# A change to a kernel

A Trainium2 kernel in raw Bass. Each change is traced through the code before it is run; then its result is given, and at the end why.

## The inputs

From the reference program:

~~~python
kernel_name = 'mk_seq_preln_d1_jaxref_r2_e58ca8'
~~~

The reference program's inputs, by name, type and shape:

~~~text
L0_attn_x: float32 [16, 1024, 512]
L0_attn_A_log: float32 [512, 16]
L0_attn_D: float32 [512]
L0_attn_x_proj_w: float32 [96, 512]
L0_attn_dt_proj_w: float32 [512, 64]
L0_attn_dt_proj_b: float32 [512]
L0_ffn_attention_mask: float32 [4, 1, 2048, 2048]
L0_ffn_position_ids: int32 [4, 2048]
L0_ffn_router_w: float32 [512, 1]
L0_ffn_router_b: float32 [1]
L0_ffn_wq: float32 [512, 512]
L0_ffn_wk: float32 [512, 512]
L0_ffn_wv: float32 [512, 512]
L0_ffn_wo: float32 [512, 512]
L0_ffn_w1: float32 [512, 2048]
L0_ffn_w2: float32 [2048, 512]
L0_ffn_ln1: float32 [512]
L0_ffn_ln2: float32 [512]
~~~

## The kernel

This version passes the check below. Parts that the changes do not touch are left out, as marked.

~~~python
from contextlib import ExitStack
import numpy as np
import concourse.bass as bass
from concourse import mybir
ALU = mybir.AluOpType
ACT = mybir.ActivationFunctionType
F32 = mybir.dt.float32
BF16 = mybir.dt.bfloat16
I32 = mybir.dt.int32
U32 = mybir.dt.uint32
AX = mybir.AxisListType
P = 128
EPS = 1e-5
B, L, D, N, R = 16, 1024, 512, 16, 64
CH = 32
# ... lines 16 to 19 left out
TC = L // P
KD = D // P
HALF = 512
# ... lines 23 to 58 left out
def scan_phase(nc, semaphores, x, A_log, w_xproj, w_dt, dt_b, D_col, router_w, router_b, ident_c, nsum_c, bc_dram,
               x1_dram, w_dram, out, nb_run=B):
    with ExitStack() as ctx:
        def sb(name, shape, dt=F32):
            return ctx.enter_context(nc.sbuf_tensor(name, shape, dt))
        def ps(name, shape, dt=F32):
            return ctx.enter_context(nc.psum_tensor(name, shape, dt))
        def sem(name):
            return semaphores.enter_context(nc.semaphore(name))
# ... lines 68 to 71 left out
        ident = sb("ident", [P, P])
# ... lines 73 to 109 left out
        out_done = [sem("out_done_a"), sem("out_done_b")]
# ... lines 111 to 156 left out
        def has(b, least):
            return not isinstance(b, int) or b >= least
        def batches(eng, body):
            body(0, 0)
            if nb_run > 2:
                with eng.Fori(1, nb_run - 2, 2) as i:
                    body(i, 1)
                    body(i + 1, 0)
            body(nb_run - 1, 1)
        def is_last(b):
            return isinstance(b, int) and b == nb_run - 1
        block = ctx.enter_context(nc.Block())
        @block.sync
        def _(sp):
            HT = TC // 2
            def load_x(b, par, h):
                if has(b, 2):
                    sp.wait_ge(out_done[h], b * 16 - 16)
                sp.dma_start(xr[:, par, h * HT:(h + 1) * HT],
                             x[b].rearrange("(t p) d -> p t d", p=P)[:, h * HT:(h + 1) * HT])\
                    .then_inc(x_in[par][h], 16)
            def store_x1(b, par):
                sp.wait_ge(y_added, b * CHUNKS + CHUNKS)
                sp.dma_start(x1_dram[b].rearrange("(t p) d -> p t d", p=P), xr[:, par]).then_inc(x1_out, 16)
            def store_out(b, par, h):
                sp.wait_ge(out_made, b * TC + (h + 1) * HT)
                sp.dma_start(out[b].rearrange("(t p) d -> p t d", p=P)[:, h * HT:(h + 1) * HT],
                             xr[:, par, h * HT:(h + 1) * HT]).then_inc(out_done[h], 16)
            def repeat(b, c):
                k, r = c // NT, CH * (c % NT)
                if r == 0:
                    sp.wait_ge(dx_made[k], b + 1)
                    sp.sem_inc(repeating, 1)
                if has(b, 1) or c >= 2:
                    sp.wait_ge(dx_ready, b * CHUNKS + c - 1)
                    if c >= 2 and c - 2 in OWN_AT:
                        sp.sem_inc(repeating, 1)
                        sp.wait_ge(pool_input, pool_inputs(b, c - 2))
                    elif c < 2 and c - 2 + CHUNKS in OWN_AT:
                        sp.sem_inc(repeating, 1)
                        sp.wait_ge(pool_input, pool_inputs(b - 1, c - 2 + CHUNKS))
                for n in range(NT):
                    sp.dma_start(dxr[n * CH:(n + 1) * CH, c % 2], dxT[r:r + CH, k]).then_inc(dx_rep[c % 2], 16)
                if has(b, 1) or c >= 2:
                    sp.wait_ge(decay_ready, tile(b, c - 1, 0))
                for n in range(NT):
                    sp.dma_start(delr[n * CH:(n + 1) * CH, c % 2], delT[r:r + CH, k]).then_inc(del_rep[c % 2], 16)
            def store_bc(b):
                sp.wait_ge(aux_emptied, b * NUSE + TC + 2)
                sp.sem_inc(repeating, 1)
                if has(b, 1):
                    for s in b_in + c_in:
                        sp.wait_ge(s, b * 16 * NT)
                sp.dma_start(bc_dram, xpT[R:R + 2 * N]).then_inc(bc_out, 16)
            def spread(b, g, which):
                if g == 0 and which == 0:
                    sp.wait_ge(bc_out, b * 16 + 16)
                    sp.sem_inc(repeating, 1)
                if has(b, 1):
                    if which == 0 and g == OWN and CHUNKS - 1 in OWN_AT:
                        sp.wait_ge(pool_input, pool_inputs(b - 1, CHUNKS - 1))
                    elif which == 0:
                        sp.wait_ge(inp_ready, inputs(b - 1, CHUNKS - 1, g) + 1)
                    else:
                        sp.wait_ge(ch_ready, tile(b - 1, CHUNKS - 1, g) + 1)
                row = which * N + g * NT
                for n in range(NT):
                    sp.dma_start((bmat, cmat)[which][n * CH:(n + 1) * CH, g],
                                 bc_dram[row + n:row + n + 1].to_broadcast([CH, L]))\
# ... lines 226 to 228 left out
            for dst, src in ((ident[:], ident_c), (nsum[:], nsum_c), (xproj[:], w_xproj), (dtw[:], w_dt),
                             (dtb[:], dt_b), (dcol[:], D_col), (a_neg[:], A_log), (rw[:], router_w),
                             (rb[:], router_b)):
                sp.dma_start(dst, src).then_inc(consts_in, 16)
# ... lines 233 to 239 left out
            def body(b, par):
                final = is_last(b)
                for c in range(CHUNKS):
# ... lines 243 to 249 left out
                    if has(b, 1):
                        if c == 0:
                            store_x1(b - 1, 1 - par)
                        if c in STORE_LOAD:
                            store_out(b - 1, 1 - par, STORE_LOAD.index(c))
                    if final:
                        continue
                    if c in STORE_LOAD:
                        load_x(b + 1, 1 - par, STORE_LOAD.index(c))
                    if c == COPY_PROJ[1][0] + 1:
                        store_bc(b + 1)
                    if c == CHUNKS - 2:
                        for g in range(GROUPS):
                            spread(b + 1, g, 0)
                    if c == CHUNKS - 1:
                        for g in range(2, GROUPS):
# ... lines 266 to 281 stand in the diff
                u = USE[key]
                if has(b, 1) or u > 0:
                    pe.wait_ge(aux_emptied, b * NUSE + u)
            def turn_xhat(b, t):
                aux_free(b, ("xhat", t))
                pe.wait_ge(xh_ready, b * TC + t + 1)
                for k in range(KD):
                    last = pe.transpose(aux[:, k * P:(k + 1) * P], xh[:, t % 2, k * P:(k + 1) * P], ident[:])
                last.then_inc(aux_full, 1)
            def project(b, par, h, ks=range(KD)):
                if 0 in ks:
                    aux_free(b, ("proj", h))
                for k in ks:
                    last = pe.matmul(aux[0:R + 2 * N, :], xproj[:, k, :],
                                     xhT[:, xhat_slot(k, par)[0], xhat_slot(k, par)[1], h * HALF:(h + 1) * HALF],
                                     start=(k == 0), stop=(k == KD - 1))
                if KD - 1 in ks:
                    last.then_inc(aux_full, 1)
# ... lines 300 to 305 left out
            def sum_states(b, par, c, g):
# ... lines 307 to 316 left out
                for q in range(4):
                    last = pe.matmul(ps_y[q * CH:(q + 1) * CH, 0:2 * P], nsum[:],
                                     ch[:, g, q * 2 * P:(q + 1) * 2 * P],
                                     start=False, stop=(g == GROUPS - 1))
                last.then_inc(ch_summed, 1)
            def turn_y(b, par, c):
                pe.wait_ge(ysb_ready, b * CHUNKS + c + 1)
                for t in range(2):
                    out_t = ps_y[:, (2 + t) * P:(3 + t) * P]
                    x_t = xr[:, par, :, c * CH:(c + 1) * CH].rearrange("p (q t) d -> p t q d", t=2)[:, t]
                    pe.matmul(out_t, ysb[:, t * P:(t + 1) * P], ident[:], start=True, stop=False)
                    last = pe.matmul(out_t.rearrange("p (q d) -> p q d", q=4), ident[:], x_t, start=False, stop=True)
                last.then_inc(yt_ready, 1)
# ... lines 330 to 364 left out
            turn_y(nb_run - 1, 1, CHUNKS - 1)
            pe.wait_ge(wcol_ready, nb_run)
            pe.wait_ge(aux_emptied, nb_run * NUSE)
            pe.transpose(aux[0:nb_run * TC, 0:P], wcol[:, 0:nb_run * TC], ident[:]).then_inc(wt_ready, 1)
        @block.scalar
        def _(act):
# ... lines 371 to 428 left out
            def sums(b, par, steps, norm, m, chain_act):
                n = b * LN_ACT
                for i in steps:
# ... lines 432 to 445 left out
            def ln1_sums(b, par, steps):
                if 0 in steps:
# ... lines 448 to 451 left out
                sums(b, par, steps, 0, m1, ln1_act)
                if 16 in steps:
                    rstd(b, ln1_act, r1, m1)
            def ln2_sums(b, par, steps):
                if 0 in steps:
# ... lines 457 to 460 left out
                sums(b, par, steps, 1, m2, ln2_act)
                if 16 in steps:
# ... lines 463 to 588 left out
            last = nb_run - 1
            copy_y(last, CHUNKS - 1)
            copy_x1(last, 1, CHUNKS - 1)
            copy_rw(last, nb_run * NUSE)
            ln2_sums(last, 1, range(17))
            for t in range(TC):
                make_out(last, 1, t)
        @block.vector
        def _(dve):
# ... lines 598 to 605 left out
            def scan(b, c, g):
# ... lines 607 to 613 left out
                nc.vector.tensor_tensor_scan(hid[:, g, :], decay[:, g % 2, :], inp[:, g, :],
                                             0.0, ALU.mult, ALU.add).then_inc(hid_ready, 1)
            def router(b, par, h):
# ... lines 617 to 621 left out
                for t in range(4 * h, 4 * h + 4):
                    if has(b, 1) or t > 0:
                        dve.wait_ge(router_sum, b * TC + t)
                    nc.vector.scalar_tensor_tensor(junk[:], xr[:, par, t, :], m2[:, 1, t:t + 1], aux[:],
                                                   ALU.add, ALU.mult, accum_out=r2[:, 8, t:t + 1])\
# ... lines 627 to 629 left out
            for k in range(KD):
                nc.vector.tensor_scalar(dskip[:, k, :], ident[:], dcol[:, k:k + 1], None, ALU.mult)\
# ... lines 632 to 650 left out
            last = nb_run - 1
            for h in range(2):
                router(last, 1, h)
            dve.wait_ge(wt_ready, 1)
            nc.vector.tensor_copy(wrow[0:nb_run * TC], aux[0:nb_run * TC, 0:P]).then_inc(wrow_ready, 1)
        @block.gpsimd
        def _(pool):
            def newton(b, m, r, chain, chain_act, per):
# ... lines 659 to 665 left out
                nc.gpsimd.tensor_scalar(r[:, 3, :], r[:, 5, :], -0.5, 1.5, ALU.mult, ALU.add).then_inc(chain, 1)
# ... lines 667 to 674 left out
            def ln2_finish(b):
# ... lines 676 to 679 left out
                nc.gpsimd.tensor_scalar(r2[:, 7, :], r2[:, 4, :], 1.0, None, ALU.add).then_inc(ln2, 1)
            def route(b):
# ... lines 682 to 685 left out
                nc.gpsimd.tensor_tensor(wcol[:, bass.ds(b * TC, TC)], r2[:, 3, :], rb[:].to_broadcast([P, TC]),
                                        ALU.add).then_inc(wcol_ready, 1)
# ... lines 688 to 692 left out
            def delta(b, par, k, step):
                n = b * KD * 3 + k * 3
                if step == 0:
                    pool.wait_ge(z_act, b * KD * ZACT + k * ZACT + ZACT)
                    nc.gpsimd.tensor_tensor(tu[:], tu[:], te[:], ALU.add).then_inc(delta_step, 1)
                elif step == 1:
                    pool.wait_ge(delta_step, n + 1)
                    nc.gpsimd.tensor_tensor(delT[:, k, :], delT[:, k, :], tu[:], ALU.add).then_inc(delta_step, 1)
                elif step == 2:
                    pool.wait_ge(aux_emptied, b * NUSE + USE[("z", k, 1)] + 1)
                    pool.wait_ge(delta_step, n + 2)
                    nc.gpsimd.tensor_tensor(delT[:, k, :], delT[:, k, :], dxT[:, k, :], ALU.add)\
# ... lines 705 to 730 left out
                            ln2_finish(b - 1)
                        if (c, g) == ROUTED and has(b, 1):
                            route(b - 1)
                    if c + 1 in OWN_AT:
                        make_input(b, c + 1)
            ln1_finish(0)
            for k, steps in ((0, 4), (1, 3)):
                for step in range(steps):
                    delta(0, 0, k, step)
# ... lines 740 to 745 stand in the diff
BM, SM = 4, 2048
LOWEST = -3.0e38
MAGIC = 12582912.0
TWO_PI_HI = 6.28125
TWO_PI_LO = 2 * np.pi - TWO_PI_HI
MLP = {"h2T", "up0", "up1", "up2", "up3", "gT0", "gT1", "gT2", "gT3", "down"}
AHEAD = ("hnT", "v")
BANK_USES = {
    "t0": ["up0", "up2", "gT0", "gT2", "hnT", "v"],
# ... lines 755 to 760 left out
def use_number(i, use):
    bank = BANK_OF[use]
    uses = BANK_USES[bank]
    ahead = len(AHEAD) if bank == "t0" else 0
    if isinstance(i, int) and i == -1:
        return AHEAD.index(use)
    if isinstance(i, int) and i == 0:
        return ahead + [u for u in uses if u not in MLP].index(use)
    skipped = sum(u in MLP for u in uses)
    if isinstance(i, int) and i == B:
# ... lines 771 to 777 stand in the diff
        def sem(name):
            return semaphores.enter_context(nc.semaphore(name))
        banks = {name: ctx.enter_context(nc.psum_tensor(f"ps_{name}", [P, n, HALF], F32))
                 for name, n in (("s", 4), ("t0", 1), ("t1", 1), ("m0", 1), ("m1", 1))}
        one = {name: banks[name][:, 0, :] for name in ("t0", "t1", "m0", "m1")}
        ident = sb("identf", [P, P])
        token = sb("token", [P, TC])
        batch = sb("batch", [B, 3])
        inv = sb("inv", [P, HD // 2])
# ... lines 787 to 798 left out
        idx_bc = sb("idx_bc", [P, B, K])
        pos_i = sb("pos_i", [P, B], I32)
        pos_f = sb("pos_f", [P, B])
        cos = sb("cos", [P, B, HD // 2])
        sin = sb("sin", [P, B, HD // 2])
# ... lines 804 to 811 left out
        hnT = sb("hnT", [P, KD, P])
# ... lines 813 to 817 left out
        GT = sb("GT", [P, TC, P])
# ... lines 819 to 824 left out
        h2T = sb("h2T", [P, KD, P])
        act_up = sb("act_up", [P, F])
        gT = sb("gT", [P, F // P, P])
        row = sb("row", [P, 2, D])
        wts = act_up[0:B].rearrange("p (e t) -> p e t", e=2)
        sel16 = gT[0:B]
        ang = act_up[:, 0:4 * B * HD // 2].rearrange("p (e b f) -> p e b f", e=4, b=B)
        sq = sb("sq", [P, D], BF16)
        sq2 = sb("sq2", [P, D], BF16)
# ... lines 834 to 839 stand in the diff
        topk = sem("topk")
# ... lines 841 to 846 stand in the diff
        free = {b: sem(f"free_{b}") for b in banks}
        idx_copied = sem("idx_copied")
        x_in = [sem("xg_even"), sem("xg_odd")]
        m_in = sem("m_in")
        scattered = [sem("scattered_even"), sem("scattered_odd")]
        norm = sem("norm")
        norm_act = sem("norm_act")
        norm2 = sem("norm2")
        norm2_act = sem("norm2_act")
# ... lines 856 to 865 left out
        SETUP_DMAS = 5
        WEIGHT_DMAS = 8
        def steps(eng, body):
# ... lines 869 to 876 left out
        def attention(i):
            return not (isinstance(i, int) and i == B)
        def final(i):
            return isinstance(i, int) and i == B - 1
        def mlp(i):
            return not (isinstance(i, int) and i == 0)
        def fill(pe, i, use):
            n = use_number(i, use)
            if not (isinstance(n, int) and n == 0):
                pe.wait_ge(free[BANK_OF[use]], n)
        def filled(eng, i, use):
            eng.wait_ge(full[BANK_OF[use]], use_number(i, use) + 1)
            return BANK_OF[use]
        block = ctx.enter_context(nc.Block())
# ... lines 891 to 899 stand in the diff
        @block.gpsimd
        def _(pool):
            def take_index(a, dst, j):
                nc.gpsimd.tensor_copy(dst, cols_i[:, j, bass.ds(a, 1)]).then_inc(idx_copied, 1)
            def gather_x(a, par):
                if has_batch(a, 2):
                    pool.wait_ge(x_in[par], (a - par) * 8)
                    pool.wait_ge(based, a - 1)
                take_index(a, idx_x[:, par], 0)
                pool.wait_ge(idx_copied, copied_before(a, "x") + 1)
                pool.sem_inc(gathering, 1)
                pool.indirect_dma_start(
                    out=xg[:, par, :], out_offset=None, in_=x1_dram,
                    in_offset=bass.IndirectOffsetOnAxis(ap=idx_x[:, par], axis=0)).then_inc(x_in[par], 16)
            def gather_mask(a, par):
                if has_batch(a, 1):
                    pool.wait_ge(m_in, a * 16)
                    pool.wait_ge(full["s"], use_number(a - 1, "GT") + 1)
                take_index(a, idx_m[:, par], 2)
                pool.wait_ge(idx_copied, copied_before(a, "mask") + 1)
                pool.sem_inc(gathering, 1)
                pool.indirect_dma_start(
                    out=rows_m[:], out_offset=None, in_=mask,
                    in_offset=bass.IndirectOffsetOnAxis(ap=idx_m[:, par], axis=0)).then_inc(m_in, 16)
# ... lines 924 to 932 left out
            def copied_before(a, which):
                if which == "out":
                    i = a + 1
                    if isinstance(i, int) and i >= B - 1:
# ... lines 937 to 939 left out
                if isinstance(a, int) and a <= 1:
                    return 2 * a + at
                return 3 * (a - 1) + 1 + at
            def has_batch(a, least):
                return not isinstance(a, int) or a >= least
            def body(i, par):
                if not (isinstance(i, int) and i >= B - 1):
                    gather_x(i + 1, 1 - par)
                    gather_mask(i + 1, 1 - par)
# ... lines 949 to 965 stand in the diff
            last = pe.transpose(one["t0"][:, 4 * B:5 * B], top[:], ident[0:B, 0:B])
            last.then_inc(cols_full, 1)
            for b in range(B):
                last = pe.matmul(banks["s"][:, b // 4, (b % 4) * K:(b % 4 + 1) * K], sel16[:, b, :],
                                 rows_f[:, 4, :], start=True, stop=True)
            last.then_inc(idxbc_full, 1)
            def turn(bank, src, n=KD):
                for k in range(n):
                    last = pe.transpose(one[bank][:, k * P:(k + 1) * P], src[:, k * P:(k + 1) * P], ident[:])
                last.then_inc(full[bank], 1)
            def product(bank, xT, w, n):
                for k in range(n):
                    last = pe.matmul(one[bank], xT[:, k, :], w(k), start=(k == 0), stop=(k == n - 1))
                last.then_inc(full[bank], 1)
            def turn_hn(i):
                pe.wait_ge(norm, (i + 1) * NORM + NORM)
                fill(pe, i, "hnT")
                turn("t0", hn)
            def values(i, ks=range(KD)):
                if 0 in ks:
                    pe.wait_ge(free["t0"], use_number(i, "hnT") + 1)
                    fill(pe, i, "v")
                for k in ks:
                    last = pe.matmul(one["t0"], hnT[:, k, :], w_qkv[:, 2, k, :], start=(k == 0), stop=(k == KD - 1))
                if KD - 1 in ks:
                    last.then_inc(full["t0"], 1)
            def down(i, j):
                pe.wait_ge(free[BANK_OF[f"gT{j}"]], use_number(i, f"gT{j}") + 1)
                for k in range(4 * j, 4 * j + 4):
                    last = pe.matmul(one["m1"], gT[:, k, :], w_2[:, k, :], start=(k == 0), stop=(k == F // P - 1))
                if j == 3:
                    last.then_inc(full["m1"], 1)
# ... lines 998 to 1011 stand in the diff
                    turn("t1", h2[:, pm, :])
                if attention(i):
                    pe.wait_ge(m_in, a * 16 + 16)
                    fill(pe, i, "GT")
                    for t in range(TC):
                        last = pe.transpose(banks["s"][:, t // 4, (t % 4) * P:(t % 4 + 1) * P],
                                            rows_m[:, t * P:(t + 1) * P], ident[:])
                    last.then_inc(full["s"], 1)
                if mlp(i):
                    pe.wait_ge(free["t1"], use_number(i, "h2T") + 1)
# ... lines 1022 to 1024 left out
                if attention(i):
# ... lines 1026 to 1029 left out
                    pe.wait_ge(free["s"], use_number(i, "GT") + 1)
                    pe.wait_ge(onehot_ready, a + 1)
                    fill(pe, i, "mask")
                    for t in range(TC):
                        last = pe.matmul(one["m0"][:, 0:K], GT[:, t, :], onehot[:, t, :],
                                         start=(t == 0), stop=(t == TC - 1))
                    last.then_inc(full["m0"], 1)
                    pe.wait_ge(free["m0"], use_number(i, "qT") + 1)
                    pe.wait_ge(free["m1"], use_number(i, "kT") + 1)
                    fill(pe, i, "scores")
                    for k in range(KD):
                        for j in range(4):
                            last = pe.matmul(banks["s"][:, j, k * K:k * K + KS], qkT[j * HD:(j + 1) * HD, 0, k, :],
                                             qkT[j * HD:(j + 1) * HD, 1, k, 0:KS], start=True, stop=True)
                    last.then_inc(full["s"], 1)
                if mlp(i):
                    for j in range(4):
                        bank = BANK_OF[f"up{j}"]
                        pe.wait_ge(free[bank], use_number(i, f"up{j}") + 1)
# ... lines 1049 to 1053 left out
                if attention(i):
                    pe.wait_ge(soft, a * SOFT + 5)
                    fill(pe, i, "aT")
                    for k in range(KD):
                        for j in range(4):
                            last = pe.transpose(banks["s"][0:KS, k, j * P:(j + 1) * P], prob[:, 4 * j + k, 0:KS],
                                                ident[:])
                        if k == 1:
                            last.then_inc(half_turned, 1)
                    last.then_inc(full["s"], 1)
                    if not final(i):
                        turn_hn(i)
                if attention(i):
                    pe.wait_ge(free["s"], use_number(i, "aT") + 1)
                    pe.wait_ge(free["t0"], use_number(i - 1, "v") + 1)
                    fill(pe, i, "o")
                    for k in range(KD):
                        if k == 2:
                            pe.wait_ge(o_ready, a + 1)
                        for j in range(4):
                            last = pe.matmul(one["m0"][j * HD:(j + 1) * HD, k * P:(k + 1) * P],
                                             vsb[0:KS, par, (4 * k + j) * HD:(4 * k + j + 1) * HD],
                                             probT[0:KS, 4 * k + j, :], start=True, stop=True)
                    last.then_inc(full["m0"], 1)
                    if not final(i):
                        values(i)
                    pe.wait_ge(free["m0"], use_number(i, "o") + 1)
                    fill(pe, i, "attn")
                    product("m1", oT, lambda k: w_o[:, k, :], KD)
# ... lines 1083 to 1089 stand in the diff
                        .then_inc(folded, 1)
            for k in range(KD):
                nc.scalar.activation(w_1[:, k, :], w_1[:, k, :], ACT.Copy, scale=g2[:, k:k + 1]).then_inc(folded, 1)
            def copy(i, use, dst, rows=P):
                bank = filled(act, i, use)
                nc.scalar.activation(dst, one[bank][0:rows].rearrange("p (k t) -> p k t", t=P) if dst.ndim == 3
                                     else one[bank][0:rows], ACT.Copy).then_inc(free[bank], 1)
            def inverse_root(chain, n, chain_act, na, var, spare, root):
                act.wait_ge(chain, n)
                nc.scalar.activation(spare, var, ACT.Ln).then_inc(chain_act, 1)
                act.wait_ge(chain_act, na + 1)
                nc.scalar.activation(root, spare, ACT.Exp, scale=-0.5).then_inc(chain_act, 1)
            def prepare(a, par):
# ... lines 1103 to 1105 left out
                if not (isinstance(a, int) and a == 0):
                    act.wait_ge(norm_act, a * 5)
                nc.scalar.activation(sq[:], xn[:, par, :], ACT.Square, accum_out=v[:, 8:9]).then_inc(norm_act, 1)
                inverse_root(norm, a * NORM + 14, norm_act, a * 5 + 3, v[:, 9:10], v[:, 10:11], v[:, 11:12])
            nc.scalar.preload_act_table_set("natural_log_exp_and_others")
            prepare(0, 0)
            def copy_ahead(i, par):
                if not (isinstance(i, int) and i == -1):
                    act.wait_ge(full["m1"], use_number(i, "k") + 1)
                copy(i, "hnT", hnT[:])
            def copy_v(i, par):
# ... lines 1117 to 1127 stand in the diff
                    copy(i, "h2T", h2T[:])
                if mlp(i):
                    for j in range(4):
                        bank = filled(act, i, f"up{j}")
                        nc.scalar.activation(act_up[:, j * HALF:(j + 1) * HALF], one[bank],
                                             ACT.Gelu_apprx_tanh).then_inc(free[bank], 1)
# ... lines 1134 to 1139 stand in the diff
                if attention(i):
                    nc.scalar.preload_act_table_set("natural_log_exp_and_others")
                    act.wait_ge(soft, a * SOFT + 2)
                    nc.scalar.activation(prob[:, :, 0:KS], prob[:, :, 0:KS], ACT.Exp).then_inc(exp_ready, 1)
                    if not final(i):
                        prepare(i + 1, pm)
                    act.wait_ge(half_turned, a + 1)
                    nc.scalar.activation(probT[0:KS, 0:8, :],
                                         banks["s"][0:KS, 0:2, :].rearrange("p j (k t) -> p (j k) t", t=P),
                                         ACT.Copy).then_inc(free["s"], 1)
# ... lines 1150 to 1159 left out
            steps(act, body)
        @block.vector
        def _(dve):
            V = nc.vector
            chain = [0]
            def link(ins):
                chain[0] += 1
                ins.then_inc(topk, 1)
                dve.wait_ge(topk, chain[0])
            dve.wait_ge(wts_in, 16)
            for r in range(K // 8):
                now, then = wts[:, r % 2, :], wts[:, 1 - r % 2, :]
                eight = slice(8 * r, 8 * r + 8)
                link(V.max(top[:, eight], now))
# ... lines 1174 to 1180 stand in the diff
            assert chain[0] == TOPK
            dve.wait_ge(cols_full, 1)
            t0 = one["t0"]
            for j in range(3):
                V.tensor_copy(cols_i[:, j, :], t0[:, j * B:(j + 1) * B]).then_inc(cols_done, 1)
            V.tensor_copy(notsel[:], t0[:, 3 * B:4 * B]).then_inc(cols_done, 1)
            V.tensor_copy(wsel[:], t0[:, 4 * B:5 * B]).then_inc(cols_done, 1)
            def newton(sem_, at, r0, v, t, u, r):
                V.tensor_tensor(t, r0, r0, ALU.mult).then_inc(sem_, 1)
# ... lines 1190 to 1192 left out
                V.tensor_scalar(t, u, -0.5, 1.5, ALU.mult, ALU.add).then_inc(sem_, 1)
# ... lines 1194 to 1198 left out
            def statistics(a, par):
# ... lines 1200 to 1202 left out
                if not (isinstance(a, int) and a == 0):
                    dve.wait_ge(full["t0"], use_number(a - 2, "hnT") + 1)
                if not (isinstance(a, int) and a <= 1):
# ... lines 1206 to 1208 left out
                V.tensor_tensor(c(3), st[:, 1:2], st[:, 4:5], ALU.add).then_inc(norm, 1)
                V.tensor_tensor(c(4), st[:, 1:2], st[:, 4:5], ALU.subtract).then_inc(norm, 1)
                V.tensor_tensor(c(5), st[:, 2:3], st[:, 5:6], ALU.add).then_inc(norm, 1)
# ... lines 1212 to 1214 left out
                V.tensor_scalar(c(5), c(5), 1.0 / D, EPS, ALU.mult, ALU.add).then_inc(norm, 1)
                dve.wait_ge(norm, at + 7)
                V.scalar_tensor_tensor(c(0), c(6), 0.25, c(5), ALU.mult, ALU.add).then_inc(norm, 1)
            def centre(a, par):
# ... lines 1219 to 1222 left out
                V.tensor_scalar(xn[:, par, :], xg[:, par, :], c(1), c(6), ALU.subtract, ALU.mult).then_inc(norm, 1)
            def mean_square(a, par):
                dve.wait_ge(norm_act, a * 5 + 3)
                V.tensor_scalar(column(par, 9), column(par, 8), 1.0 / D, 1e-6, ALU.mult, ALU.add).then_inc(norm, 1)
# ... lines 1227 to 1232 left out
                V.tensor_scalar(hn[:], xn[:, par, :], c(14), None, ALU.mult).then_inc(norm, 1)
            def make_base(a, par):
                if not (isinstance(a, int) and a <= 1):
                    dve.wait_ge(row_ready, a - 1)
                V.scalar_tensor_tensor(base[:, par, :], xn[:, par, :], notsel[:, bass.ds(a, 1)], xg[:, par, :],
                                       ALU.mult, ALU.add).then_inc(based, 1)
            dve.wait_ge(cols_done, 5)
            statistics(0, 0)
            centre(0, 0)
# ... lines 1242 to 1269 stand in the diff
                    dve.wait_ge(full["m0"], use_number(a - 1, "mask") + 1)
                V.tensor_tensor(onehot[:], idx_bc[:, bass.ds(a, 1), :].to_broadcast([P, TC, K]),
                                token[:].unsqueeze(2).to_broadcast([P, TC, K]), ALU.is_equal)\
                 .then_inc(onehot_ready, 1)
            def rotate(i, j):
                bank = filled(dve, i, ("q", "k")[j])
                at = i * ROPE + 6 * j
                x = one[bank].rearrange("p (h e f) -> p h e f", h=H, e=2)
                r = rot[:].rearrange("p (h e f) -> p h e f", h=H, e=2)
                y = qk[:, j, :].rearrange("p (h e f) -> p h e f", h=H, e=2)
                s3 = [P, H, HD // 2]
                c = cos[:, bass.ds(i, 1), :].to_broadcast(s3)
                s = sin[:, bass.ds(i, 1), :].to_broadcast(s3)
                if not (isinstance(i, int) and i == 0):
                    dve.wait_ge(full[("m0", "m1")[j]], use_number(i - 1, ("qT", "kT")[j]) + 1)
                if not (isinstance(i, int) and i == 0 and j == 0):
                    dve.wait_ge(rope, at)
                V.tensor_tensor(y[:, :, 0, :], x[:, :, 0, :], c, ALU.mult).then_inc(rope, 1)
                V.tensor_tensor(r[:, :, 0, :], x[:, :, 1, :], s, ALU.mult).then_inc(rope, 1)
                V.tensor_tensor(y[:, :, 1, :], x[:, :, 1, :], c, ALU.mult).then_inc(rope, 1)
                V.tensor_tensor(r[:, :, 1, :], x[:, :, 0, :], s, ALU.mult).then_inc(rope, 1)
                dve.wait_ge(rope, at + 4)
                V.tensor_tensor(y[:, :, 0, :], y[:, :, 0, :], r[:, :, 0, :], ALU.subtract).then_inc(rope, 1)
# ... lines 1293 to 1298 stand in the diff
                        dve.wait_ge(rope, i * ROPE + 6 * j + 4)
                        dve.sem_inc(free[BANK_OF[use]], 1)
                    one_hot(a)
# ... lines 1302 to 1307 stand in the diff
                    V.tensor_copy(msel[:], one[bank][:, 0:K]).then_inc(free[bank], 1)
                    filled(dve, i, "scores")
                    dve.wait_ge(free[bank], use_number(i, "mask") + 1)
                    if not (isinstance(i, int) and i == 0):
                        dve.wait_ge(full["s"], use_number(i - 1, "aT") + 1)
                    at = a * SOFT
                    p3 = prob[:, :, 0:KS]
                    s3 = banks["s"][:].rearrange("p j (k t) -> p (j k) t", t=K)[:, :, 0:KS]
                    V.scalar_tensor_tensor(p3, s3, float(1 / np.sqrt(np.float32(HD))),
                                           msel[:, 0:KS].unsqueeze(1).to_broadcast([P, H, KS]), ALU.mult, ALU.add)\
                     .then_inc(free["s"], 1)
                    dve.wait_ge(free["s"], use_number(i, "scores") + 1)
                    V.tensor_reduce(mx[:, 0, :], p3, AX.X, ALU.max).then_inc(soft, 1)
                    dve.wait_ge(soft, at + 1)
                    V.tensor_tensor(p3, p3, mx[:, 0, :].unsqueeze(2).to_broadcast([P, H, KS]), ALU.subtract)\
# ... lines 1323 to 1327 left out
                    V.tensor_reduce(mx[:, 1, :], p3, AX.X, ALU.add).then_inc(soft, 1)
# ... lines 1329 to 1333 left out
                    V.tensor_tensor(p3, p3, mx[:, 2, :].unsqueeze(2).to_broadcast([P, H, KS]), ALU.mult)\
# ... lines 1335 to 1337 left out
                    dve.wait_ge(full["s"], use_number(i, "aT") + 1)
                    V.tensor_copy(probT[0:KS, 8:16, :],
                                  banks["s"][0:KS, 2:4, :].rearrange("p j (k t) -> p (j k) t", t=P))\
                     .then_inc(o_ready, 1)
                if mlp(i):
                    bank = filled(dve, i, "down")
                    V.tensor_tensor(x1f[:, pm, :], one[bank], x1f[:, pm, :], ALU.add).then_inc(free[bank], 1)
                    dve.wait_ge(free[bank], use_number(i, "down") + 1)
                    if not (isinstance(i, int) and i < 3):
                        dve.wait_ge(scattered[pm], (m - pm) * 8)
                    dve.wait_ge(based, m + 1)
                    V.scalar_tensor_tensor(row[:, pm, :], x1f[:, pm, :], wsel[:, bass.ds(m, 1)], base[:, pm, :],
                                           ALU.mult, ALU.add).then_inc(row_ready, 1)
                if attention(i):
# ... lines 1352 to 1356 left out
                    V.tensor_tensor(x1f[:, par, :], one[bank], xn[:, par, :], ALU.add).then_inc(norm2, 1)
                    dve.wait_ge(norm2, n2 + 1)
                    dve.sem_inc(free[bank], 1)
                    dve.wait_ge(norm2_act, a * 3 + 1)
                    V.tensor_scalar(v[:, 17:18], v[:, 16:17], 1.0 / D, 1e-6, ALU.mult, ALU.add).then_inc(norm2, 1)
                    dve.wait_ge(norm2_act, a * 3 + 3)
                    newton(norm2, n2 + 2, v[:, 19:20], v[:, 17:18], v[:, 20:21], v[:, 21:22], v[:, 22:23])
                    V.tensor_scalar(h2[:, par, :], x1f[:, par, :], v[:, 22:23], None, ALU.mult).then_inc(norm2, 1)
            steps(dve, body)
NORM = 19
NORM2 = 7
ROPE = 12
SOFT = 5
TOPK = 3 * (K // 8) + 5
ANGLE = 9
# ... lines 1372 to 1382 stand in the diff
    batch_rows[np.arange(B), np.arange(B)] = 1
    b = np.arange(B)
    bm = np.minimum(b, BM - 1)
    inv = 1.0 / np.float32(10000.0) ** (np.arange(0, HD, 2, dtype=np.float32) / np.float32(HD))
    return {
        "ident": np.eye(P, dtype=np.float32),
        "state_sum": (m[:, None] % CH == np.arange(CH)[None]).astype(np.float32),
        "batch_rows": batch_rows,
        "token": (m[:, None] + P * np.arange(TC)[None]).astype(np.float32),
        "batch_first": np.stack([b * L, bm * SM, bm * SM * (SM // L)], 1).astype(np.float32),
        "inv_freq": np.broadcast_to(inv.astype(np.float32), (P, HD // 2)),
    }
def kernel(**inputs):
    import numpy as np
# ... lines 1397 to 1399 left out
    i = {k: np.asarray(v) for k, v in inputs.items()}
    def rows(w):
        return w.reshape(-1, P, w.shape[1]).transpose(1, 0, 2)
    arrays = {
        "x": i["L0_attn_x"],
        "A_log": i["L0_attn_A_log"].reshape(CHUNKS, CH, GROUPS, NT).transpose(3, 1, 0, 2).reshape(P, TILES),
        "w_xproj": rows(i["L0_attn_x_proj_w"].T),
        "w_dt": i["L0_attn_dt_proj_w"].T,
        "dt_b": i["L0_attn_dt_proj_b"].reshape(KD, P).T,
        "D_col": i["L0_attn_D"].reshape(KD, P).T,
        "router_w": np.broadcast_to(i["L0_ffn_router_w"].reshape(1, D), (P, D)),
        "router_b": np.broadcast_to(i["L0_ffn_router_b"].reshape(1, 1), (P, 1)),
# ... lines 1412 to 1418 left out
    arrays.update(shape_constants(np))
    arrays = {k: np.ascontiguousarray(v) for k, v in arrays.items()}
# ... lines 1421 to 1430 left out
~~~

## The check

Each version is built for the chip and then run in the instruction-level simulator with its race detector on. The run must end, and the outputs must be finite and agree with the reference within bounds. A version can fail by a data race, a semaphore race, a deadlock, NaN or inf, wrong values, a read of memory that it has not written, or a refusal by the build. The simulator fills memory that was never written with NaN and refuses most reads of bytes that still belong to an earlier tile. The race detector takes semaphore waits and drains, with what follows from them, as order. Queue order serves between TensorE's matmuls and transposes, except in the row-tile case below; on another engine it does not order a compute instruction's write after an earlier compute instruction's read, whatever the distance. It also counts as data races, when nothing orders them, two engines on one PSUM bank and 32-partition quadrant, reads included; two matmuls from different row tiles of one tiling mode into one bank and quadrant; and two Pool instructions in which different Q7 cores both read or both write the same 16 partitions, the cores being counted from each operand's start partition. A wait on an engine's compute instruction covers its earlier compute instructions. Most reads of SBUF or PSUM bytes last written under another tensor's name are refused, padding included.

## Change 1, to the kernel above

~~~diff
--- before.py
+++ after.py
@@ -266,16 +266,14 @@
                             spread(b + 1, g, 1)
             batches(sp, body)
             store_x1(nb_run - 1, 1)
-            for h in range(2):
-                store_out(nb_run - 1, 1, h)
             sp.wait_ge(wrow_ready, 1)
             sp.dma_start(w_dram.rearrange("b (t p) -> (b t) p", p=P)[0:nb_run * TC], wrow[0:nb_run * TC])\
                 .then_inc(w_out, 16)
+            for h in range(2):
+                store_out(nb_run - 1, 1, h)
             sp.wait_ge(w_out, 16)
             sp.wait_ge(bc_out, 16 * nb_run)
             sp.wait_ge(x1_out, 16 * nb_run)
-            for h in range(2):
-                sp.wait_ge(out_done[h], 16 * nb_run)
         @block.tensor
         def _(pe):
             def aux_free(b, key):
@@ -740,6 +738,7 @@
             batches(pool, body)
             ln2_finish(nb_run - 1)
             route(nb_run - 1)
+    return out_done
 K = 128
 KS = K - 1
 H, HD, F = 16, 32, 2048
@@ -771,7 +770,7 @@
         return i * len(uses) - skipped + [u for u in uses if u in MLP].index(use)
     return ahead + i * len(uses) - skipped + uses.index(use)
 def ffn_phase(nc, semaphores, w_dram, x1_dram, out, mask, pos, wq, wk, wv, wo, w1, w2, ln1, ln2, ident_c, sel16_c, token_c,
-              batch_c, inv_c):
+              batch_c, inv_c, out_done):
     with ExitStack() as ctx:
         def sb(name, shape, dt=F32):
             return ctx.enter_context(nc.sbuf_tensor(name, shape, dt))
@@ -834,6 +833,7 @@
         st = sb("st", [P, 6])
         v1 = sb("v1", [P, 2, 24])
         mx = sb("mx", [P, 3, H])
+        setup_in = sem("setup_in")
         loaded = sem("loaded")
         wts_in = sem("wts_in")
         folded = sem("folded")
@@ -841,6 +841,7 @@
         cols_full = sem("cols_full")
         cols_done = sem("cols_done")
         idxbc_full = sem("idxbc_full")
+        pos_first = sem("pos_first")
         pos_in = sem("pos_in")
         angle = sem("angle")
         full = {b: sem(f"full_{b}") for b in banks}
@@ -891,9 +892,11 @@
         @block.sync
         def _(sp):
             sp.dma_start(wts[:, 0, :], w_dram).then_inc(wts_in, 16)
+            for h in range(2):
+                sp.wait_ge(out_done[h], 16 * B)
             for dst, src in ((ident[:], ident_c), (sel16[:], sel16_c), (token[:], token_c), (batch[:], batch_c),
                              (inv[:], inv_c)):
-                sp.dma_start(dst, src).then_inc(loaded, 16)
+                sp.dma_start(dst, src).then_inc(setup_in, 16)
             for dst, src in ((w_qkv[:, 0], wq), (w_qkv[:, 1], wk), (w_qkv[:, 2], wv), (g1[:], ln1), (w_o[:], wo),
                              (g2[:], ln2), (w_1[:], w1), (w_2[:], w2)):
                 sp.dma_start(dst, src).then_inc(loaded, 16)
@@ -949,17 +952,20 @@
                 if mlp(i):
                     scatter(i - 1, 1 - par)
             pool.wait_ge(cols_done, 5)
-            gather_x(0, 0)
-            gather_mask(0, 0)
-            for b in range(B):
+            def gather_pos(b, arrived):
                 pool.indirect_dma_start(
                     out=pos_i[:, b:b + 1], out_offset=None, in_=pos,
                     in_offset=bass.IndirectOffsetOnAxis(ap=cols_i[:, 1, b:b + 1], axis=0),
-                ).then_inc(pos_in, 16)
+                ).then_inc(arrived, 16)
+            gather_x(0, 0)
+            gather_pos(0, pos_first)
+            gather_mask(0, 0)
+            for b in range(1, B):
+                gather_pos(b, pos_in)
             steps(pool, body)
         @block.tensor
         def _(pe):
-            pe.wait_ge(loaded, 16 * (SETUP_DMAS + WEIGHT_DMAS))
+            pe.wait_ge(setup_in, 16 * SETUP_DMAS)
             pe.wait_ge(topk, TOPK)
             for j in range(4):
                 last = pe.transpose(one["t0"][:, j * B:(j + 1) * B], rows_f[:, j, :], ident[0:B, 0:B])
@@ -998,14 +1004,16 @@
             pe.wait_ge(folded, FOLDED)
             pe.wait_ge(cols_done, 5)
             turn_hn(-1)
-            values(-1)
-            pe.wait_ge(cols_done, 6)
+            pe.wait_ge(free["t0"], use_number(-1, "hnT") + 1)
             def body(i, par):
                 a, m, pm = i, i - 1, 1 - par
                 if attention(i):
                     for j, use in enumerate(("q", "k")):
                         fill(pe, i, use)
                         product(BANK_OF[use], hnT, lambda k, j=j: w_qkv[:, j, k, :], KD)
+                if not mlp(i):
+                    values(-1)
+                    pe.wait_ge(cols_done, 6)
                 if mlp(i):
                     pe.wait_ge(norm2, m * NORM2 + NORM2)
                     fill(pe, i, "h2T")
@@ -1083,7 +1091,7 @@
             steps(pe, body)
         @block.scalar
         def _(act):
-            act.wait_ge(loaded, 16 * (SETUP_DMAS + WEIGHT_DMAS))
+            act.wait_ge(loaded, 16 * WEIGHT_DMAS)
             for j in range(3):
                 for k in range(KD):
                     nc.scalar.activation(w_qkv[:, j, k, :], w_qkv[:, j, k, :], ACT.Copy, scale=g1[:, k:k + 1])\
@@ -1117,11 +1125,13 @@
                 if not (isinstance(i, int) and i <= 0):
                     act.wait_ge(full["m0"], use_number(i - 1, "o") + 1)
                 copy(i, "v", vsb[:, par, :])
+            def sine_and_cosine(first, last, steps):
+                act.wait_ge(angle, steps)
+                nc.scalar.activation(sin[:, first:last], ang[:, 0, first:last], ACT.Sin).then_inc(angle, 1)
+                nc.scalar.activation(cos[:, first:last], ang[:, 1, first:last], ACT.Sin).then_inc(angle, 1)
             copy_ahead(-1, 0)
+            sine_and_cosine(0, 1, ANGLE)
             copy_v(-1, 0)
-            act.wait_ge(angle, ANGLE)
-            nc.scalar.activation(sin[:], ang[:, 0], ACT.Sin).then_inc(angle, 1)
-            nc.scalar.activation(cos[:], ang[:, 1], ACT.Sin).then_inc(angle, 1)
             def body(i, par):
                 a, m, pm = i, i - 1, 1 - par
                 if mlp(i):
@@ -1134,6 +1144,8 @@
                 if attention(i):
                     copy(i, "qT", qkT[:, 0])
                     copy(i, "kT", qkT[:, 1])
+                if not mlp(i):
+                    sine_and_cosine(1, B, 2 * ANGLE + 2)
                 if mlp(i):
                     for j in range(4):
                         copy(i, f"gT{j}", gT[:, 4 * j:4 * j + 4, :])
@@ -1174,7 +1186,7 @@
                 link(V.max_index(topi[:, eight], top[:, eight], now))
                 link(V.match_replace(then, top[:, eight], now, LOWEST))
             link(V.tensor_copy(rows_f[:, 4, :], topi[:]))
-            dve.wait_ge(loaded, 16 * (SETUP_DMAS + WEIGHT_DMAS))
+            dve.wait_ge(setup_in, 16 * SETUP_DMAS)
             for j, scale in enumerate((1.0, 1.0, 2.0)):
                 link(V.tensor_scalar(rows_f[:, j, :], rows_f[:, 4, :], scale, batch[:, j:j + 1], ALU.mult, ALU.add))
             link(V.tensor_scalar(rows_f[:, 3, :], top[:], top[:, K - 1:K], None, ALU.is_le))
@@ -1242,28 +1254,31 @@
             mean_square(0, 0)
             scale_rows(0, 0)
             make_base(0, 0)
-            dve.wait_ge(idxbc_full, 1)
-            V.tensor_copy(idx_bc[:].rearrange("p b k -> p (b k)"),
-                          banks["s"][:].rearrange("p j k -> p (j k)")).then_inc(cols_done, 1)
-            dve.wait_ge(cols_done, 6)
             n = [0]
             def angle_step(ins):
                 n[0] += 1
                 ins.then_inc(angle, 1)
                 dve.wait_ge(angle, n[0])
-            dve.wait_ge(pos_in, 16 * B)
-            angle_step(V.tensor_copy(pos_f[:], pos_i[:]))
-            f3 = [P, B, HD // 2]
-            angle_step(V.tensor_tensor(ang[:, 2], pos_f[:].unsqueeze(2).to_broadcast(f3),
-                                       inv[:].unsqueeze(1).to_broadcast(f3), ALU.mult))
-            angle_step(V.tensor_scalar(ang[:, 3], ang[:, 2], float(1 / (2 * np.pi)), MAGIC, ALU.mult, ALU.add))
-            angle_step(V.tensor_scalar(ang[:, 1], ang[:, 3], MAGIC, None, ALU.subtract))
-            angle_step(V.scalar_tensor_tensor(ang[:, 3], ang[:, 1], -TWO_PI_HI, ang[:, 2], ALU.mult, ALU.add))
-            angle_step(V.scalar_tensor_tensor(ang[:, 2], ang[:, 1], -TWO_PI_LO, ang[:, 3], ALU.mult, ALU.add))
-            angle_step(V.tensor_scalar(ang[:, 0], ang[:, 2], 3.1415925, -3.1415925, ALU.min, ALU.max))
-            angle_step(V.scalar_tensor_tensor(ang[:, 3], ang[:, 0], -1.0, ang[:, 0], ALU.mult, ALU.max))
-            angle_step(V.tensor_scalar(ang[:, 1], ang[:, 3], -1.0, float(np.pi / 2), ALU.mult, ALU.add))
+            def angles(first, last):
+                f3 = [P, last - first, HD // 2]
+                e = lambda j: ang[:, j, first:last]
+                angle_step(V.tensor_copy(pos_f[:, first:last], pos_i[:, first:last]))
+                angle_step(V.tensor_tensor(e(2), pos_f[:, first:last].unsqueeze(2).to_broadcast(f3),
+                                           inv[:].unsqueeze(1).to_broadcast(f3), ALU.mult))
+                angle_step(V.tensor_scalar(e(3), e(2), float(1 / (2 * np.pi)), MAGIC, ALU.mult, ALU.add))
+                angle_step(V.tensor_scalar(e(1), e(3), MAGIC, None, ALU.subtract))
+                angle_step(V.scalar_tensor_tensor(e(3), e(1), -TWO_PI_HI, e(2), ALU.mult, ALU.add))
+                angle_step(V.scalar_tensor_tensor(e(2), e(1), -TWO_PI_LO, e(3), ALU.mult, ALU.add))
+                angle_step(V.tensor_scalar(e(0), e(2), 3.1415925, -3.1415925, ALU.min, ALU.max))
+                angle_step(V.scalar_tensor_tensor(e(3), e(0), -1.0, e(0), ALU.mult, ALU.max))
+                angle_step(V.tensor_scalar(e(1), e(3), -1.0, float(np.pi / 2), ALU.mult, ALU.add))
+            dve.wait_ge(pos_first, 16)
+            angles(0, 1)
             assert n[0] == ANGLE
+            dve.wait_ge(idxbc_full, 1)
+            V.tensor_copy(idx_bc[:].rearrange("p b k -> p (b k)"),
+                          banks["s"][:].rearrange("p j k -> p (j k)")).then_inc(cols_done, 1)
+            dve.wait_ge(cols_done, 6)
             dve.wait_ge(angle, ANGLE + 2)
             def one_hot(a):
                 if not (isinstance(a, int) and a == 0):
@@ -1293,6 +1308,8 @@
                 V.tensor_tensor(y[:, :, 1, :], y[:, :, 1, :], r[:, :, 1, :], ALU.add).then_inc(rope, 1)
             def body(i, par):
                 a, m, pm = i, i - 1, 1 - par
+                if isinstance(i, int) and i == 1:
+                    dve.wait_ge(angle, 2 * ANGLE + 4)
                 if attention(i):
                     for j, use in enumerate(("q", "k")):
                         rotate(i, j)
@@ -1302,6 +1319,11 @@
                     bank = filled(dve, i, "GT")
                     V.tensor_scalar(GT[:], banks["s"][:, 0:2, :].rearrange("p j (k t) -> p (j k) t", t=P),
                                     LOWEST, None, ALU.max).then_inc(free[bank], 1)
+                    if not mlp(i):
+                        dve.wait_ge(pos_in, 16 * (B - 1))
+                        n[0] += 2
+                        angles(1, B)
+                        assert n[0] == 2 * ANGLE + 2
                     bank = filled(dve, i, "mask")
                     if not (isinstance(i, int) and i == 0):
                         dve.wait_ge(soft, a * SOFT)
@@ -1372,11 +1394,12 @@
 FOLDED = 3 * KD + KD
 def layernorm_scan_and_chosen_tokens(nc, a, out, x1_dram, w_dram, bc_dram):
     with ExitStack() as semaphores:
-        scan_phase(nc, semaphores, a["x"], a["A_log"], a["w_xproj"], a["w_dt"], a["dt_b"], a["D_col"],
+        out_done = scan_phase(
+                   nc, semaphores, a["x"], a["A_log"], a["w_xproj"], a["w_dt"], a["dt_b"], a["D_col"],
                    a["router_w"], a["router_b"], a["ident"], a["state_sum"], bc_dram, x1_dram, w_dram, out)
         ffn_phase(nc, semaphores, w_dram, x1_dram.rearrange("b l d -> (b l) d"), out.rearrange("b l d -> (b l) d"),
                   a["mask"], a["pos"], a["wq"], a["wk"], a["wv"], a["wo"], a["w1"], a["w2"], a["ln1"], a["ln2"],
-                  a["ident"], a["batch_rows"], a["token"], a["batch_first"], a["inv_freq"])
+                  a["ident"], a["batch_rows"], a["token"], a["batch_first"], a["inv_freq"], out_done)
 def shape_constants(np):
     m = np.arange(P)
     batch_rows = np.zeros((B, B, P), np.float32)
~~~

### Trace

1. Hunks in order.
 - Scan tail, sync: the `w_dram` store moves ahead of the last two `store_out`; the two `out_done` waits leave. `scan_phase` returns `out_done`.
 - `ffn_phase` takes `out_done`; new semaphores `setup_in`, `pos_first`.
 - FFN sync: `wts` load, then the `out_done` waits, then 5 loads on `setup_in` and 8 on `loaded`.
 - Pool: index order becomes x(0), pos(0), mask(0), pos(1..15); `pos_first` gets one, `pos_in` fifteen.
 - PE: waits `setup_in`; `values(-1)` and the `cols_done` 6 wait move into body(0) after q and k (banks t0, m0, m1, s).
 - ACT: waits `loaded` 128; Sin split into batch 0 and batches 1..15.
 - DVE: waits `setup_in`; angles split the same way; the `idx_bc` copy moves later; a wait of 22 on `angle` at i == 1.

2. Scan tail. Can the reordered sync queue block itself? `wrow_ready` comes from DVE after `wt_ready`, which PE gives after `wcol_ready` and `aux_emptied`. The printed ends of those chains name no `out_done`. `store_out` waits `out_made`, made by ACT's `make_out`. The `w_dram` store needs neither final `store_out`. No cycle.

3. What do the removed waits leave exposed? The last `store_out` DMAs read `xr[:, 1]` and write `out`. DRAM first: the FFN scatter into `out` follows `cols_done` 5 on Pool. That follows `cols_full` from PE, after `pe.wait_ge(setup_in, 80)`. The setup loads are issued only after `sp.wait_ge(out_done[h], 16 * B)`. B is 16, so the count is 256, the full total for sixteen stores. The `out` side closes. `w_dram` is read after `w_out` 16 and `x1_dram` after `x1_out` 256, both still waited in the scan.

4. SBUF side: which FFN writes precede the `out_done` waits? The `wts[:, 0, :]` load into `act_up[0:16]`, and after `wts_in` DVE's `top`, `topi`, the other half of `wts`, and `rows_f[:, 4, :]`. ACT starts after `loaded` 128, PE after `setup_in`, Pool after `cols_done`; all follow `out_done`. DVE's later writes follow `setup_in`. The exposure is those few tensors against `xr`, 2 x 8 x 512 x 4 = 32768 bytes per partition.

5. Do they share addresses? The allocation lines of `xr`, `top`, `topi` and `rows_f` are left out, so the overlap cannot be decided. The printed part gives bounds only. `act_up` is declared after `idx_bc` (8 KiB), `cos`, `sin`, `hnT`, `GT`, `h2T` and left-out tensors. These include at least weights of 24, 8, 32 and 32 KiB if they lie earlier. The small top-k tensors total about 3.5 KiB, possibly near the bottom. The scan's visible constants (`ident` 512, `xproj` 1536, `dtw` 2048, `rw` 2048 and small ones) come to about 6.5 KiB. If those stand below `xr`, the two sets are disjoint. This remains the open risk; nothing printed shows an overlap.

6. `setup_in` and `loaded`. DVE uses `batch`, `token` and `inv` after `setup_in` 80: all five arrived. PE uses `ident` and `sel16` after the same wait. ACT waits 128 for all eight weights. PE first reads `w_qkv` after `folded`, incremented by ACT after `loaded` 128, so `w_o` and `w_2`, which ACT does not scale, are also covered. Both counts are full totals, so the Trainium skill's warning on DMA counts (DMA: Bandwidth & Descriptors) that intermediate values prove nothing does not bite.

7. Pool. `gather_pos(0, pos_first)` reads `cols_i[:, 1, 0:1]` after `cols_done` 5. DVE waits `pos_first` 16, one DMA. The remaining range(1, 16) gives 15 x 16 = 240, equal to `pos_in` 16 * (B - 1). `pos_i` columns are disjoint. `idx_copied` increments keep their order x, mask.

8. `angle` counts. `angles(0, 1)`: nine steps, n = 9, assert holds. ACT `sine_and_cosine(0, 1, 9)` gives 11. DVE waits `ANGLE + 2` = 11. In body(0) `n[0] += 2` gives 11, nine steps reach 20, and the assert `2 * ANGLE + 2` = 20 holds. ACT waits 20 and reaches 22, which is `2 * ANGLE + 4`. Each stretch has a single incrementing engine, handed over by a wait: no semaphore race.

9. Shapes. `ang[:, 0, 1:16]` is [P, 15, 16], as is `sin[:, 1:16]`. The broadcast `f3` is [P, 1, 16] or [P, 15, 16]. Bytes written by the second `angles` are disjoint from those of batch 0.

10. Does the start deadlock? PE: `turn_hn(-1)`, wait `free["t0"]` 1 from ACT's `copy_ahead(-1)`, then q and k, first uses of their banks. ACT: after `copy_ahead`, waits `angle` 9. DVE reaches it with `pos_first` alone, after `make_base(0, 0)`, whose `prepare(0, 0)` ACT has already run. ACT then `copy_v(-1)`, needing `values(-1)`, which PE issues after q and k without waiting on DVE's rotate. DVE's `idxbc_full` was given by PE earlier. It proceeds.

11. Body(0). ACT copies `qT`, `kT`, then waits `angle` 20. DVE order: rotate, one_hot, GT, `angles(1, B)`, mask. GT needs PE's transposes of `rows_m`, after `cols_done` 6, given by DVE before its body. The lines 1026 to 1029 that turn q and k are left out, but they stand after GT on PE and need DVE's rotate only as far as shown. DVE's angles need only `pos_in`, which Pool issues before its body. No cycle.

12. PSUM. Bank s holds the `idx_bc` product until DVE's copy; `values(-1)`, q and k use t0, m0, m1. PE writes s for GT only after `cols_done` 6. For t0, `values` waits `free["t0"]` 1, after ACT's read; turn_hn(0) has use number 2 and waits for both `hnT` and `v` copies. Closed.

13. `hnT`: `values(-1)` now reads it later than k. ACT overwrites it in `copy_ahead(0)`, after `full["t0"]` for turn_hn(0), issued on PE after `values(-1)`. The PSUM page of the Trainium skill gives matmuls completing in program order, so that wait covers the read.

14. `act_up` reuse: is ACT's Gelu write in body(1) ordered after ACT's second Sin read? Queue order alone would not serve. ACT's `h2T` copy follows the Sin, and PE waits `free["t1"]` for it before `up0`; ACT waits `full` of up0. DVE's angle reads end by `angle` 20, on which ACT waited. Closed.

15. `cos` and `sin` at i = 1: suppose `steps`, left out, passes a symbolic 1, so the `i == 1` wait vanishes. Is rotate(1) still ordered? ACT's Exp is after Sin, the transposed `probT` copy feeds PE's o, and DVE's body(0) waits for `attn`, produced after `free["s"]` for aT, including that ACT copy. A wait on ACT's later instruction covers the Sin. Either way it is ordered.

16. Sin tables: Copy is filler in every set per the ScalarE page, and the `natural_log_exp_and_others` preload precedes Exp. A set is loaded before each activation that needs one.

17. Weighing. Counts, bank uses and dependency chains all close. The riskiest access is the `wts` load and DVE top-k writes beside the last `store_out` reads of `xr`; its layout is unseen, and `sp.wait_ge(out_done[h], 16 * B)` closes everything after it. The forecast is a pass, with a data race there as the alternative.

Verdict before the run: it passes the check (chance of passing: 72 in 100).

### Result

The version passed the check. It also gave the right result on a Trainium2 chip.

## Why change 1 passed

A near version failed with a data race:

~~~text
RaceCondition: Single-core race (core 0)
WRITE(hnT) without proper synchronization with prior op READ(hnT) which is PE instruction #6943, but this WRITE is only synchronized with PE instructions through #6938.
Prior Instruction I-11247 :  PE Matmult out=[dt.float32@ps_m1_set:[[512, 128], [1, 512]]] in=[dt.float32@w_qkv_set+2048:[[6144, 128], [1, 512]], dt.float32@hnT_set:[[512, 128], [1, 128]]] start_tensor_calc=True stop_tensor_calc=False tile_size=(128, 128) tile_position=(0, 0) 
[cut]
~~~

From that version to this one:

~~~diff
--- before.py
+++ after.py
@@ -1005,4 +1005,5 @@
             pe.wait_ge(cols_done, 5)
             turn_hn(-1)
+            pe.wait_ge(free["t0"], use_number(-1, "hnT") + 1)
             def body(i, par):
                 a, m, pm = i, i - 1, 1 - par
~~~

It could most easily have broken where q and k overtook `values(-1)`. `values` itself holds `pe.wait_ge(free["t0"], use_number(-1, "hnT") + 1)`, which is 1. In the kernel before the change it ran ahead of body(0), so that wait also protected the q and k products, which read `hnT`. Change 1 moves `values(-1)` behind them. The added wait after `turn_hn(-1)` keeps the order: ACT's `copy(i, "hnT", hnT[:])` increments `free["t0"]`, and only then does PE read `hnT`.

The near version lacks only this line. Its message names the k product: out `ps_m1`, `w_qkv_set+2048`, reading `hnT`, PE #6943. The write is not named by engine; likely it is ACT's copy in `copy_ahead(-1, 0)`, the only printed writer of `hnT`. It is ordered only after PE #6938, likely the last transpose of `turn_hn(-1)`; four q matmuls, 6939 to 6942, then precede 6943.

The deciding rule, that a read on one engine and a write on another need a wait, comes from the message and from the Trainium skill's overview, which says the engines run in parallel and synchronize only through semaphores. The chip run shows the passing version right; the near version on a chip is not run.

The trace in hindsight. The forecast was right. Step 10 met the deciding line, "wait `free["t0"]` 1 from ACT's `copy_ahead(-1)`, then q and k", but used it only to rule out deadlock. It never said that q and k read `hnT`, nor that the old protection sat inside `values(-1)`. Step 13 tested only the later overwrite of `hnT`. Step 17 ranked the `out_done` overlap as riskiest instead. Steps 2, 5, 11 and 15 rest partly on left-out lines: scan chains, allocations, q and k turns, and DVE's wait for `attn`. The pass settles the doubt of step 5 for the simulator: no race was reported between the early top-k writes and the last `xr` reads.

To carry over. When a helper that begins with a semaphore wait is moved behind other work on its engine, list which of the overtaking instructions read the same buffer, and check that a wait for its writer still stands before them.
